# A change to a kernel

A Trainium2 kernel in raw Bass for eight cores. Each change is traced through the code before it is run; then its result is given, and at the end why.

## The inputs

From the reference program:

~~~python
kernel_name = 'mk_macaron_d1_jaxref_1024_852b52'
def setup_inputs(seed: int = 0):
    np.random.seed(seed)
    _w = jnp.asarray
    def _L0_attn_setup():
        import jax, jax.numpy as jnp
        import numpy as np
        N_HEAD = 16
        LATENT = 32
        def _rotate_half(x):
            xe = x[..., ::2]
            xo = x[..., 1::2]
            return jnp.stack((-xo, xe), axis=-1).reshape(x.shape)
        def _rope_tables(T, latent_dim, dtype):
            inv_freq = 1.0 / 10000.0 ** (jnp.arange(0, latent_dim, 2, dtype=jnp.float32) / latent_dim)
            t = jnp.arange(T, dtype=jnp.float32)
            freqs = jnp.outer(t, inv_freq)
            cos = jnp.repeat(jnp.cos(freqs), 2, axis=-1)[:, :latent_dim]
            sin = jnp.repeat(jnp.sin(freqs), 2, axis=-1)[:, :latent_dim]
            return (cos.astype(dtype), sin.astype(dtype))
        key = jax.random.key(seed)
        ks = jax.random.split(key, 14)
        C = 1024
        hd = C // N_HEAD
        L = LATENT
        s = 0.02
        return {'x': jax.random.normal(ks[0], (4, 2048, C), jnp.float32), 'c_attn_w': jax.random.normal(ks[1], (3 * C, C), jnp.float32) * s, 'c_attn_b': jnp.zeros((3 * C,), jnp.float32), 'q2l_w': jax.random.normal(ks[2], (L, hd), jnp.float32) * s, 'q2l_b': jnp.zeros((L,), jnp.float32), 'kv2l_w': jax.random.normal(ks[3], (L, hd), jnp.float32) * s, 'kv2l_b': jnp.zeros((L,), jnp.float32), 'l2o_w': jax.random.normal(ks[4], (hd, L), jnp.float32) * s, 'l2o_b': jnp.zeros((hd,), jnp.float32), 'wqk_w': jax.random.normal(ks[5], (L, L), jnp.float32) * s, 'wqk_b': jnp.zeros((L,), jnp.float32), 'cproj_w': jax.random.normal(ks[6], (C, C), jnp.float32) * s, 'cproj_b': jnp.zeros((C,), jnp.float32)}
    _L0_attn_in = _L0_attn_setup()
    def _L0_ffn_setup():
        import jax, jax.numpy as jnp
        import numpy as np
        R = 64
        key = jax.random.key(seed)
        k1, k2, k3 = jax.random.split(key, 3)
        B, S, D_IN, D_OUT = (8, 4096, 1024, 1024)
        x = jax.random.normal(k1, (B, S, D_IN), dtype=jnp.float32)
        weight = jax.random.normal(k2, (D_OUT, D_IN), dtype=jnp.float32) * (1.0 / np.sqrt(D_IN))
        disha = jax.random.normal(k3, (R, D_OUT), dtype=jnp.float32) * 0.01
        return {'x': x, 'weight': weight, 'disha': disha}
    _L0_ffn_in = _L0_ffn_setup()
    _d = {
        "L0_attn_x": _L0_attn_in["x"],
        "L0_attn_c_attn_w": _L0_attn_in["c_attn_w"],
        "L0_attn_c_attn_b": _L0_attn_in["c_attn_b"],
        "L0_attn_q2l_w": _L0_attn_in["q2l_w"],
        "L0_attn_q2l_b": _L0_attn_in["q2l_b"],
        "L0_attn_kv2l_w": _L0_attn_in["kv2l_w"],
        "L0_attn_kv2l_b": _L0_attn_in["kv2l_b"],
        "L0_attn_l2o_w": _L0_attn_in["l2o_w"],
        "L0_attn_l2o_b": _L0_attn_in["l2o_b"],
        "L0_attn_wqk_w": _L0_attn_in["wqk_w"],
        "L0_attn_wqk_b": _L0_attn_in["wqk_b"],
        "L0_attn_cproj_w": _L0_attn_in["cproj_w"],
        "L0_attn_cproj_b": _L0_attn_in["cproj_b"],
        "L0_ffn_weight": _L0_ffn_in["weight"],
        "L0_ffn_disha": _L0_ffn_in["disha"],
    }
    _x0 = _d["L0_attn_x"]
    _d["L0_attn_x"] = jax.random.normal(jax.random.fold_in(jax.random.key(seed), 1), (32, 2048, 1024), dtype=_x0.dtype)
    del _x0
    return _d
~~~

## The kernel

This version passes the check below. Parts that the changes do not touch are left out, as marked.

~~~python
import math
import numpy as np
import ml_dtypes
import contextlib
import concourse.bass as bass
import concourse.mybir as mybir
from concourse.bass_utils import run_bass_kernel_spmd
F32 = mybir.dt.float32
BF16 = mybir.dt.bfloat16
AF = mybir.ActivationFunctionType
ALU = mybir.AluOpType
AX = mybir.AxisListType
BF = ml_dtypes.bfloat16
N_CORES = 8
D = 1024
LAT = 32
T = 512
NXA = 6
NXC = 5
NX = NXA + NXC
NKV = 5
ISQL = 1.0 / math.sqrt(LAT)
EPS = 1e-5
class Counts:
    def __init__(self, known=None):
        self.known = known
        self.total = {}
        self.marks = {}
        self.seen = {}
        self.sems = {}
    def up(self, sem, key, by=1):
        self.total[sem] = self.total.get(sem, 0) + by
        self.marks[sem, key] = self.total[sem]
        return self.sems[sem], by
    def at(self, sem, key):
        return 1 if self.known is None else self.known.marks[sem, key]
    def wait_ge(self, eng, who, sem, key):
        v = self.at(sem, key)
        if self.known is not None and self.seen.get((who, sem), 0) < v:
            self.seen[who, sem] = v
            eng.wait_ge(self.sems[sem], v)
def _host_consts(seq):
    a = np.arange(0, LAT, 2, dtype=np.float32) / np.float32(LAT)
    inv = (np.float32(1.0) / (np.float32(10000.0) ** a)).astype(np.float32)
    t = np.arange(seq, dtype=np.float32)
    freqs = np.outer(t, inv).astype(np.float32)
    cos = np.repeat(np.cos(freqs), 2, axis=1)[:, :LAT]
    sin = np.repeat(np.sin(freqs), 2, axis=1)[:, :LAT]
    sgn = np.where(np.arange(LAT) % 2 == 0, 1.0, -1.0).astype(np.float32)
    cos4 = np.ascontiguousarray(np.tile(cos.T, (4, 1)))
    sin4 = np.ascontiguousarray(np.tile((sin * sgn[None, :]).T, (4, 1)))
    causal = (np.arange(128)[:, None] <= np.arange(128)[None, :]).astype(np.float32)
    ident = np.eye(128, dtype=np.float32)
    swap = ident[np.arange(128) ^ 1]
    headsum = np.zeros((128, 32), np.float32)
    for r in range(4):
        headsum[32 * r:32 * r + 32, r] = 1.0
    pick = np.zeros((128, 128), np.float32)
    pick[0] = 1.0
    pick[32] = 1.0
    consts = np.concatenate([causal, ident, swap, np.ones((128, 128), np.float32), pick, headsum], axis=1)
    return dict(cos4=cos4.astype(BF), sin4=sin4.astype(BF), consts=consts.astype(BF))
SEMS = (["pe_done", "dve_done", "act_done", "pool_done", "const_in", "small_in", "disha_in",
         "cpb_in", "rope_in", "xt_in"]
        + ["me_in%d" % i for i in range(8)] + ["w_in%d" % i for i in range(12)] + ["cp_in"]
        + ["xin%d" % i for i in range(NX)] + ["out%d" % i for i in range(NX)])
def build_program(bpc, seq):
    counted = Counts()
    _lay_down(bpc, seq, counted)
    final = Counts(counted)
    return _lay_down(bpc, seq, final)
def _ahead(n, ns):
    o = [("F1", 0, 0), ("F1", 0, 1), ("st2", 0), ("F1", 1, 0), ("F1", 1, 1),
         ("ap2", 0), ("st2", 1), ("F1", 2, 0), ("T2", 0), ("F1", 2, 1), ("ap2", 1),
         ("st2", 2), ("F1", 3, 0), ("T2", 1), ("F1", 3, 1), ("ap2", 2), ("st2", 3)]
    if n == 0:
        o += [("T2", 2), ("ap2", 3), ("T2", 3)]
        for m in range(0, 8, 2):
            o += [("QK", m), ("QK", m + 1), ("fold", 8 + m // 2), ("R", m), ("R", m + 1)] + ([("NQ",)] if m == 4 else [])
        o += [("V", 0), ("V", 1), ("NK",), ("V", 2), ("MB",), ("V", 3)]
        for m, k in enumerate([k for k in o if k[0] == "F1"]):
            o.insert(o.index(k) + 1, ("fold", m))
    else:
        o += [("V", 0), ("T2", 2), ("ap2", 3), ("V", 1), ("T2", 3)]
        o += [("QK", 0), ("QK", 1), ("R", 0), ("R", 1), ("QK", 2), ("QK", 3), ("R", 2), ("R", 3), ("QK", 4), ("QK", 5),
              ("R", 4), ("R", 5), ("NQ",), ("QK", 6), ("QK", 7), ("R", 6), ("R", 7), ("V", 2), ("V", 3),
              ("NK",), ("MB",)]
    o = [(k[0], n) + k[1:] for k in o]
    if n == 0:
        o = [("st1", 0, j) for j in range(4)] + o + [("st1", 1, j) for j in range(4) if ns > 1]
    elif n + 1 < ns:
        for j, before in enumerate([("QK", n, 2), ("QK", n, 4), ("QK", n, 6), ("V", n, 2)]):
            o.insert(o.index(before), ("st1", n + 1, j))
    return o
def _behind(n):
    o = [("CP", 0, 0), ("CP", 0, 1), ("st3", 0), ("CP", 1, 0), ("CP", 1, 1), ("ap3", 0), ("st3", 1),
         ("CP", 2, 0), ("T3", 0), ("CP", 2, 1), ("ap3", 1), ("st3", 2), ("F2", 0, 0), ("T3", 1), ("F2", 0, 1),
         ("CP", 3, 0), ("CP", 3, 1), ("ap3", 2), ("st3", 3), ("F2", 1, 0), ("T3", 2), ("F2", 1, 1), ("ap3", 3),
         ("F2", 2, 0), ("T3", 3), ("F2", 2, 1), ("F2", 3, 0), ("F2", 3, 1)]
    return [(k[0], n) + k[1:] for k in o]
TENSOR = {"F1": 8, "QK": 8, "V": 8, "F2": 8, "CP": 5, "R": 3, "T2": 4, "T3": 4, "NQ": 1, "NK": 1, "CF": 3, "CE": 12}
VECTOR = {"st1": 6, "st2": 6, "st3": 6, "ap2": 3, "ap3": 3, "F1": 3, "QK": 6, "V": 3, "CP": 3, "F2": 3,
          "NQ": 3, "NK": 4, "MB": 2, "CF": 3, "CE": 6}
PARTS = {"F1": 4, "QK": 4, "V": 4, "F2": 4, "CP": 2}
def _last(n):
    o = []
    for j in range(4):
        o += [("CP", n, j, 0), ("CP", n, j, 1)] + ([("ap3", n, j - 1)] if j else []) + [("st3", n, j)]
        o += [("T3", n, 0)] if j == 2 else []
    o += [("F2", n, 0, 0), ("T3", n, 1), ("F2", n, 0, 1), ("ap3", n, 3)]
    for j in range(1, 4):
        o += [("F2", n, j, 0)] + ([("T3", n, j + 1)] if j < 3 else []) + [("F2", n, j, 1)]
    return o
def _project():
    return [("CF", 0, g, h) for g in range(4) for h in range(2)] + [("CE", 0, 0), ("CE", 0, 1)]
def _split(o):
    out = []
    for k in o:
        n = PARTS.get(k[0], 1)
        out += [("part", k, p, n) for p in range(n - 1)] + [k]
    return out
def _tensor(k):
    u = k[1] if k[0] == "part" else k
    return TENSOR.get(u[0], 0) / PARTS.get(u[0], 1)
def _vector(k):
    return VECTOR.get(k[0], 0)
def _cost(k):
    return _tensor(k) + 0.5 * _vector(k)
# ... lines 129 to 141 left out
def _behind_of(s, nt, ns):
    if s == ns:
        return [ns - 1]
    if nt < 3:
        return [s - 1] if s >= 1 else []
    t = s % nt
    late = [] if t == 0 else [s - 2, s - 1] if t == nt - 1 else [s - 2]
    return [n for n in late if n >= 0]
def _plan(s, bpc, seq):
    nt = seq // T
    ns = bpc * nt
    def nchunks(m):
        return 4 * (m % nt) + 4
# ... lines 155 to 158 left out
    if s < 0:
        return fill
    held = [("mask", s - 1, 4 * nchunks(s - 1) - 1), ("PV", s - 1, 4 * nchunks(s - 1) - 1), ("end", s - 1, 3)]
    if s == ns:
        return held + [("rinv", s - 1, 3), ("ymul", s - 1, 3)] + fill
# ... lines 164 to 171 left out
    def take(upto, tensor=999, vector=999):
        nonlocal done, i
        while i < len(fill) and done + _cost(fill[i]) / 2 <= upto and tensor > 0 and vector > 0:
            done += _cost(fill[i])
            tensor -= _tensor(fill[i])
            vector -= _vector(fill[i])
            o.append(fill[i])
            i += 1
# ... lines 180 to 183 left out
    for c in range(4 * n):
# ... lines 185 to 192 left out
        if c > 0:
# ... lines 194 to 198 left out
            if c % n == 2 and c > n:
                o.append(("ymul", s, c // n - 1))
        o += [("mask", s, c)] if c + 1 < 4 * n else []
        take(upto)
    return o + fill[i:]
def _lay_down(bpc, seq, K):
    NT = seq // T
    NS = bpc * NT
    NSUB = 4 * NS
    nc = bass.Bass("TRN2", target_bir_lowering=False)
    def dram(name, shape, dt=F32, kind="ExternalInput"):
        return nc.dram_tensor(name, shape, dt, kind=kind).ap()
# ... lines 211 to 218 left out
    NSM = 256 + 192 + 256 + 48 + 8
# ... lines 220 to 225 left out
    def sb(name, shape, dt):
        return st.enter_context(nc.sbuf_tensor(name, shape, dt))
# ... lines 228 to 244 left out
    PT = sb("PT", [128, 3 * 4 * T], BF16)
# ... lines 246 to 270 left out
    PS = st.enter_context(nc.psum_tensor("PS", [128, 4096], F32))
    PSB = PS.bitcast(BF16)
    causal, ident, swap = consts[:, 0:128], consts[:, 128:256], consts[:, 256:384]
    ones, pick, headsum = consts[:, 384:512], consts[:, 512:640], consts[:, 640:672]
    ROPE = ((smalls[:, 0:128], smalls[:, 128:256]), (ident, swap))
# ... lines 276 to 284 left out
    y4 = y_sb.ap().rearrange("p (b g t) -> p b g t", b=3, g=4)
    PT4 = PT.ap().rearrange("p (b r t) -> p b r t", b=3, r=4)
    disha = lnT2.bitcast(F32)
    PS3 = PS.ap().rearrange("p (b w) -> p b w", b=8)
# ... lines 289 to 306 left out
    def bank(i, hi=512):
        return PS[:, 512 * i:512 * i + hi]
    def xa(i, lo=0, hi=1024):
        s = i % NXA
        return x_sb[:, 1024 * s + lo:1024 * s + hi]
    def xc(i, lo=0, hi=1024):
        s = NXA + i % NXC
        return x_sb[:, 1024 * s + lo:1024 * s + hi]
    for s in SEMS:
        K.sems[s] = st.enter_context(nc.semaphore(s))
    plan = [k for s in range(-1, NS + 1) for k in _plan(s, bpc, seq)]
    CHUNKS = [(k[1], k[2]) for k in plan if k[0] == "PV"]
    chunk_no = {k: i for i, k in enumerate(CHUNKS)}
    APPLY = [k for k in plan if k[0] in ("ap2", "ap3")]
    apply_no = {k: i for i, k in enumerate(APPLY)}
    def nchunk(n):
        return 4 * (n % NT) + 4
    step_of = {k: s for s in range(-1, NS + 1) for k in _plan(s, bpc, seq)}
    last_s = {k[1]: k for k in plan if k[0] in ("S", "SA", "SB")}
    def copier(what, n):
        s = step_of[what, n, 0]
        return ("act", "act_done") if s < 0 or s >= NS or s % NT < 2 else ("dve", "dve_done")
    def emptied(k):
        if k[0] in ("T2", "T3"):
            return copier(k[0], k[1])[1], ("ev",) + k
        return "act_done" if k[0] == "R" else "dve_done", ("ev",) + k
    UNITS = [k for k in plan if k[0] in ("F1", "T2", "CP", "T3", "QK", "R", "NQ", "NK", "MB", "V", "F2", "CF", "CE")]
    unit_no = {k: i for i, k in enumerate(UNITS)}
    def dense(k):
        return 6 + unit_no[k] % 2
    def sync_prog(sy):
        def part(i):
            n, j = divmod(i, 4)
            b, t = divmod(n, NT)
            return b, slice(T * t + 128 * j, T * t + 128 * j + 128)
        def load_x(i):
            b, rows = part(i)
            sy.dma_start(out=xa(i), in_=d_x[b, rows, :]).then_inc(*K.up("xin%d" % (i % NXA), i, 16))
        def load_rope(n):
            t = n % NT
            for dst, src in ((cos_sb, d_cos4), (sin_sb, d_sin4)):
                sy.dma_start(out=dst[:], in_=src[:, T * t:T * t + T]).then_inc(*K.up("rope_in", n, 16))
# ... lines 349 to 361 left out
        for i in range(4, min(NXA, NSUB)):
            K.wait_ge(sy, "sync", "dve_done", ("me", i - 3))
            load_x(i)
        K.wait_ge(sy, "sync", "pe_done", ("fold", 0))
        sy.dma_start(out=cpb[0:1, 0:1024], in_=d_cpb).then_inc(*K.up("cpb_in", 0, 16))
        def keep_x1(i):
            K.wait_ge(sy, "sync", "dve_done", ("ev", "F1", i // 4, i % 4, 1))
            sy.dma_start(out=x1_d[i], in_=xa(i)).then_inc(*K.up("out%d" % (i % NXA), i, 16))
        def next_x(i):
            if i + NXA < NSUB:
                K.wait_ge(sy, "sync", "out%d" % (i % NXA), i)
                K.wait_ge(sy, "sync", "dve_done", ("ap2", i // 4, i % 4))
                load_x(i + NXA)
        def load_x1(i):
            s = NXA + i % NXC
            if i >= NXC:
                K.wait_ge(sy, "sync", "out%d" % s, i - NXC)
            else:
                K.wait_ge(sy, "sync", "dve_done", ("me", min(7, s - 3)))
            K.wait_ge(sy, "sync", "out%d" % (i % NXA), i)
            sy.dma_start(out=xc(i), in_=x1_d[i]).then_inc(*K.up("xin%d" % s, i, 16))
        def store(i):
            b, rows = part(i)
            K.wait_ge(sy, "sync", "dve_done", ("ev", "F2", i // 4, i % 4, 1))
            sy.dma_start(out=d_out[b, rows, :], in_=xc(i)).then_inc(*K.up("out%d" % (NXA + i % NXC), i, 16))
        for k in plan:
            if k[0] == "F1" and k[3] == 1:
                keep_x1(4 * k[1] + k[2])
            elif k[0] == "ap2":
                i = 4 * k[1] + k[2]
                next_x(i)
                if i < NXC:
                    load_x1(i)
            elif k[0] == "F2" and k[3] == 1:
                i = 4 * k[1] + k[2]
                if 0 < i and i - 1 + NXC < NSUB:
                    load_x1(i - 1 + NXC)
                store(i)
            elif k[0] == "QK" and k[2] == 7 and k[1] + 1 < NS:
                K.wait_ge(sy, "sync", "dve_done", ("ev", "QK", k[1], 7))
                load_rope(k[1] + 1)
        for j in range(min(NXC, NSUB)):
            K.marks["out%d" % (NXA + j), "last"] = K.total["out%d" % (NXA + j)]
            K.wait_ge(sy, "sync", "out%d" % (NXA + j), "last")
    def pool_prog(pool):
        pool.memset(mhalf[:], -0.5).then_inc(*K.up("pool_done", "const"))
        pool.memset(phalf[:], 0.5).then_inc(*K.up("pool_done", "const"))
        def load_xT(n):
            b, t = divmod(n, NT)
            if n > 0:
                K.wait_ge(pool, "pool", "pe_done", ("F1", n - 1, 3, 1))
            for h in range(2):
                pool.dma_start(out=xT3[:, 4 * h:4 * h + 4, :],
                               in_=d_xT[b, 512 * h:512 * h + 512, T * t:T * t + T].rearrange(
                                   "(d p) t -> p d t", p=128)).then_inc(*K.up("xt_in", n, 16))
        def rstd(what, n, j):
            i = 4 * (int(what[2]) - 1) + j
            f = 4.0 if what == "st1" else 1.0
            K.wait_ge(pool, "pool", "dve_done", (what, n, j))
            pool.tensor_scalar(vv[:, i:i + 1], mv[:, 2 * i + 1:2 * i + 2], f, f * EPS, ALU.mult,
                               ALU.add).then_inc(*K.up("pool_done", ("vv", what, n, j)))
            K.wait_ge(pool, "pool", "pool_done", ("vv", what, n, j))
            pool.tensor_tensor(rs[:, i:i + 1], vv[:, i:i + 1], mhalf[:], ALU.pow).then_inc(
                *K.up("pool_done", ("rs", what, n, j)))
        def square(n, m):
            K.wait_ge(pool, "pool", "act_done", ("ev", "R", n, m))
            if m >= 4:
                K.wait_ge(pool, "pool", "pe_done", ("NQ", n))
            elif n > 0:
                K.wait_ge(pool, "pool", "pe_done", ("NK", n - 1))
            src = qk_dst(n, m)
            pool.tensor_tensor(sq_sb[:, T * (m % 4):T * (m % 4) + T], src, src, ALU.mult).then_inc(
                *K.up("pool_done", ("sq", n, m)))
        def bound(n):
            K.wait_ge(pool, "pool", "dve_done", ("ev", "MB", n))
            pool.tensor_tensor(mroot[:], mx[:], phalf[:], ALU.pow).then_inc(*K.up("pool_done", ("mroot", n)))
            K.wait_ge(pool, "pool", "pool_done", ("mroot", n))
            if n >= 2:
                K.wait_ge(pool, "pool", "act_done", ("exp", n - 2, 4 * nchunk(n - 2) - 1))
            pool.tensor_scalar(bexp[:, 4 * (n % 2):4 * (n % 2) + 4], mroot[:], -1.0, None,
                               ALU.mult).then_inc(*K.up("pool_done", ("bexp", n)))
        def load_slab(k):
            src = d_wattn[128 * k:128 * k + 128, :] if k < 24 else d_cpT[128 * (k - 24):128 * (k - 24) + 128, :]
            pool.dma_start(out=slab(k), in_=src).then_inc(
                *K.up("w_in%d" % (k // 2) if k < 24 else "cp_in", ("slab", k // 2), 16))
        load_xT(0)
        K.wait_ge(pool, "pool", "me_in5", 0)
        for k in range(24):
            load_slab(k)
        for k in plan:
            if k[0] in ("st1", "st2", "st3"):
                rstd(*k)
            elif k == ("fold", 0, 8):
                for i in range(24, 32):
                    load_slab(i)
            elif k[0] == "R":
                square(*k[1:])
            elif k[0] == "MB":
                bound(k[1])
            elif k[0] == "F1" and k[2:] == (3, 1) and k[1] + 1 < NS:
                load_xT(k[1] + 1)
    def parts_of(what):
        return {"S": (0, 4), "SA": (0, 2), "SB": (2, 4)}[what]
    def exp_of(what, n, i):
        half = what == "SA" and ("SA", n, i) in step_of
        return "act_done", ("expA" if half else "exp", n, i)
    def qk_dst(n, m):
        if m < 4:
            return q_sb[:, 2048 * (n % 2) + T * m:2048 * (n % 2) + T * m + T]
        return k_sb[:, 2048 * (n % NKV) + T * (m - 4):2048 * (n % NKV) + T * (m - 4) + T]
    def pe_prog(pe):
        def share(k, p, n):
            return range(8 * p // n, 8 * (p + 1) // n), start_unit(k) if p == 0 else dense(k)
        def start_unit(k):
            u = unit_no[k]
            if u >= 2:
                K.wait_ge(pe, "pe", *emptied(UNITS[u - 2]))
            return dense(k)
        def f1(n, j, h, p=3, of=4):
            ds, bk = share(("F1", n, j, h), p, of)
            K.wait_ge(pe, "pe", "xt_in", n)
            for d in ds:
                if n == 0:
                    K.wait_ge(pe, "pe", "dve_done", ("me", d))
                mm = pe.matmul(bank(bk), xT3[:, d, 128 * j:128 * j + 128],
                               me_w[:, 1024 * d + 512 * h:1024 * d + 512 * h + 512],
                               start=(d == 0), stop=(d == 7))
            if p == of - 1:
                mm.then_inc(*K.up("pe_done", ("F1", n, j, h)))
        def turn(what, n, j):
            bk = start_unit((what, n, j))
            ap = ("ap" + what[1], n, j)
            p = apply_no[ap] % 2
            K.wait_ge(pe, "pe", "dve_done", ap)
            for d in range(8):
                mm = pe.transpose(PSB4[:, bk, d, :], ln_sb[:, 1024 * p + 128 * d:1024 * p + 128 * d + 128], ident)
            mm.then_inc(*K.up("pe_done", (what, n, j)))
        def qk(n, m, p=3, of=4):
            ds, bk = share(("QK", n, m), p, of)
            for j in range(4):
                K.wait_ge(pe, "pe", *emptied(("T2", n, j)))
            if n == 0:
                K.wait_ge(pe, "pe", "act_done", ("fold", m))
            for d in ds:
                mm = pe.matmul(bank(bk), wqk_w[:, 1024 * d + 128 * m:1024 * d + 128 * m + 128],
                               lnT2_3[:, d, :], start=(d == 0), stop=(d == 7))
            if p == of - 1:
                mm.then_inc(*K.up("pe_done", ("QK", n, m)))
        def rope(n, m):
            bk = start_unit(("R", n, m))
            K.wait_ge(pe, "pe", "dve_done", ("ev", "QK", n, m))
            for i, src in enumerate((u_sb, w_sb)):
                mm = pe.matmul(bank(bk), ROPE[m // 4][i], src[:, T * (m % 2):T * (m % 2) + T],
                               start=(i == 0), stop=(i == 1))
            mm.then_inc(*K.up("pe_done", ("R", n, m)))
        def norms(what, n):
            bk = start_unit((what, n))
            K.wait_ge(pe, "pe", "pool_done", ("sq", n, 3 if what == "NQ" else 7))
            for g in range(4):
                mm = pe.matmul(PS[32 * g:32 * g + 32, 512 * bk:512 * bk + 512], headsum,
                               sq_sb[:, T * g:T * g + T], start=True, stop=True, tile_position=(0, 32 * g))
            mm.then_inc(*K.up("pe_done", (what, n)))
        def spread(n):
            bk = start_unit(("MB", n))
            K.wait_ge(pe, "pe", "dve_done", ("diag", n))
            pe.matmul(bank(bk, 128), ones, diag[:], start=True, stop=True).then_inc(*K.up("pe_done", ("MB", n)))
        def value(n, j, p=3, of=4):
            ds, bk = share(("V", n, j), p, of)
            K.wait_ge(pe, "pe", *emptied(("T2", n, j)))
            if n == 0:
                K.wait_ge(pe, "pe", "act_done", ("fold", 11))
            for d in ds:
                mm = pe.matmul(bank(bk), lnT2_3[:, d, 128 * j:128 * j + 128], wv_w[:, 512 * d:512 * d + 512],
                               start=(d == 0), stop=(d == 7))
            if p == of - 1:
                mm.then_inc(*K.up("pe_done", ("V", n, j)))
        def project(n, j, h, p=1, of=2):
            gs, bk = ((0, 1) if p == 0 else (2, 3)), start_unit(("CP", n, j, h)) if p == 0 else dense(("CP", n, j, h))
            K.wait_ge(pe, "pe", "dve_done", ("y", n, 3))
            if p == 0:
                pe.matmul(bank(bk), pick[0:64, :], c_eff[:, 512 * h:512 * h + 512], start=True, stop=False)
            for g in gs:
                mm = pe.matmul(bank(bk), y4[:, n % 3, g, 128 * j:128 * j + 128],
                               cp_w[:, 1024 * g + 512 * h:1024 * g + 512 * h + 512], start=False, stop=(g == 3))
            if p == of - 1:
                mm.then_inc(*K.up("pe_done", ("CP", n, j, h)))
        def f2(n, j, h, p=3, of=4):
            ds, bk = share(("F2", n, j, h), p, of)
            K.wait_ge(pe, "pe", *emptied(("T3", n, j)))
            for d in ds:
                mm = pe.matmul(bank(bk), lnT3_4[:, j % 2, d, :],
                               me_w[:, 1024 * d + 512 * h:1024 * d + 512 * h + 512],
                               start=(d == 0), stop=(d == 7))
            if p == of - 1:
                mm.then_inc(*K.up("pe_done", ("F2", n, j, h)))
        def scores(what, n, i):
            t = n % NT
            g, c = divmod(i, nchunk(n))
            off = max(0, 128 * (c - 4 * t))
            kt = (n - t + c // 4) % NKV
            e = chunk_no[n, i]
            if i == 0:
                K.wait_ge(pe, "pe", "act_done", ("ev", "R", n, 7))
            if e > 0:
                K.wait_ge(pe, "pe", *exp_of(what, *CHUNKS[e - 1]))
            for r in range(*parts_of(what)):
                mm = pe.matmul(PS[:, 512 * r + off:512 * r + 512],
                               k_sb[32 * r:32 * r + 32, 2048 * kt + T * g + 128 * (c % 4):
                                    2048 * kt + T * g + 128 * (c % 4) + 128],
                               q_sb[32 * r:32 * r + 32, 2048 * (n % 2) + T * g + off:2048 * (n % 2) + T * g + T],
                               start=True, stop=True, tile_position=(32 * r, 0))
            mm.then_inc(*K.up("pe_done", (what, n, i)))
        def values(n, i):
            t = n % NT
            g, c = divmod(i, nchunk(n))
            off = max(0, 128 * (c - 4 * t))
            kt = (n - t + c // 4) % NKV
            e = chunk_no[n, i]
            if c >= 4 * t:
                K.wait_ge(pe, "pe", "dve_done", ("mask", n, i))
                K.wait_ge(pe, "pe", "dve_done", ("ev", "V", n, c - 4 * t))
            else:
                K.wait_ge(pe, "pe", "act_done", ("exp", n, i))
            if c == 0 and e > 0:
                b = CHUNKS[e - 1]
                K.wait_ge(pe, "pe", "act_done", ("ln", b[0], b[1] // nchunk(b[0])))
                K.wait_ge(pe, "pe", "dve_done", ("yraw", b[0], b[1] // nchunk(b[0])))
            first, last = c == 0, c == nchunk(n) - 1
            for r in range(4):
                pe.matmul(PS[32 * r:32 * r + 32, 2048 + off:2560],
                          v_sb[:, 2048 * kt + 512 * (c % 4) + 128 * g + 32 * r:
                               2048 * kt + 512 * (c % 4) + 128 * g + 32 * r + 32],
                          PT4[:, e % 3, r, off:], start=first, stop=last, tile_position=(0, 32 * r))
            for r in range(4):
                mm = pe.matmul(PS[32 * r:32 * r + 32, 2560 + off:3072], ones[:, 0:32], PT4[:, e % 3, r, off:],
                               start=first, stop=last, tile_position=(0, 32 * r))
            mm.then_inc(*K.up("pe_done", ("PV", n, i)))
        def fold(f):
            bk = 2 + 2 * (f % 2)
            K.wait_ge(pe, "pe", "w_in%d" % f, ("slab", f))
            if f >= 2:
                K.wait_ge(pe, "pe", "act_done", ("fold", f - 2))
            else:
                K.wait_ge(pe, "pe", "dve_done", "biases")
            for k in (2 * f, 2 * f + 1):
                for c in range(8):
                    mm = pe.matmul(PS[:, 512 * (bk + k % 2) + 64 * c:512 * (bk + k % 2) + 64 * c + 64],
                                   slab(k)[:, 128 * c:128 * c + 128], bd_q if k < 8 else bd_kv, start=True, stop=True)
            mm.then_inc(*K.up("pe_done", ("fold", f)))
        def fold_cp(n, g, h):
            bk = start_unit(("CF", n, g, h))
            K.wait_ge(pe, "pe", "cp_in", ("slab", 15))
            for o in range(2):
                mm = pe.matmul(PS[64 * o:64 * o + 64, 512 * bk:512 * bk + 512], bd_l2o,
                               slab(24 + 2 * g + o)[:, 512 * h:512 * h + 512], start=True, stop=True,
                               tile_position=(0, 64 * o))
            mm.then_inc(*K.up("pe_done", ("CF", n, g, h)))
        def const_row(n, h):
            bk = start_unit(("CE", n, h))
            row = PS[0:1, 512 * bk:512 * bk + 512]
            for k in range(8):
                pe.matmul(row, l2ob8[:, k:k + 1], slab(24 + k)[:, 512 * h:512 * h + 512], start=(k == 0), stop=False)
            for g in range(4):
                K.wait_ge(pe, "pe", "dve_done", ("ev", "CF", n, g, h))
                mm = pe.matmul(row, bv4[:, g:g + 1], cp_w[:, 1024 * g + 512 * h:1024 * g + 512 * h + 512],
                               start=False, stop=(g == 3))
            mm.then_inc(*K.up("pe_done", ("CE", n, h)))
        DENSE = {"F1": f1, "QK": qk, "V": value, "F2": f2, "CP": project}
        K.wait_ge(pe, "pe", "const_in", 0)
        for c in range(8):
            K.wait_ge(pe, "pe", "act_done", ("mecast", c))
            for h in range(2):
                mm = pe.matmul(bank(h), ones, me_w[:, 1024 * c + 512 * h:1024 * c + 512 * h + 512],
# ... lines 635 to 640 left out
        for k in plan:
# ... lines 642 to 649 left out
            elif k[0] in ("T2", "T3"):
                turn(*k)
            elif k[0] == "QK":
                qk(*k[1:])
            elif k[0] == "R":
                rope(*k[1:])
            elif k[0] in ("NQ", "NK"):
                norms(*k)
            elif k[0] == "MB":
# ... lines 659 to 663 left out
            elif k[0] == "F2":
                f2(*k[1:])
            elif k[0] == "fold":
                fold(k[2])
            elif k[0] == "CF":
                fold_cp(*k[1:])
            elif k[0] == "CE":
                const_row(*k[1:])
    def turn_copy(eng, who, what, n, j):
        bk = dense((what, n, j))
        K.wait_ge(eng, who, "pe_done", (what, n, j))
        if what == "T2":
            if n > 0:
                K.wait_ge(eng, who, "pe_done", ("QK", n - 1, 7))
                K.wait_ge(eng, who, "pe_done", ("V", n - 1, 3))
            dst = lnT2_3[:, :, 128 * j:128 * j + 128]
# ... lines 680 to 685 left out
        if who == "act":
            eng.activation(dst, PSB4[:, bk, :, :], AF.Copy).then_inc(*K.up("act_done", ("ev", what, n, j)))
        else:
            eng.tensor_copy(dst, PSB4[:, bk, :, :]).then_inc(*K.up("dve_done", ("ev", what, n, j)))
    def fold_dst(f):
        if f < 8:
            return wqk3[:, :, 128 * f:128 * f + 128].rearrange("p d (o w) -> p o d w", o=2)
        return wv3[:, :, 128 * (f - 8):128 * (f - 8) + 128].rearrange("p d (o w) -> p o d w", o=2)
    def fold_src(f):
        bk = 2 + 2 * (f % 2)
        return PS3[:, bk:bk + 2, :].rearrange("p o (d w) -> p o d w", d=8)
    def dve_prog(dve):
# ... lines 698 to 717 left out
        def apply(what, n, j):
            i = 4 * n + j
            col = 4 * (int(what[2]) - 1) + j
            a = apply_no[what, n, j]
            K.wait_ge(dve, "dve", "pool_done", ("rs", "st" + what[2], n, j))
            if a >= 2:
                b = APPLY[a - 2]
                K.wait_ge(dve, "dve", "pe_done", ("T" + b[0][2], b[1], b[2]))
            dve.tensor_scalar(ln_sb[:, 1024 * (a % 2):1024 * (a % 2) + 1024], (xc if what == "ap3" else xa)(i), mv[:, 2 * col:2 * col + 1],
                              rs[:, col:col + 1], ALU.subtract, ALU.mult).then_inc(*K.up("dve_done", (what, n, j)))
        def f1_add(n, j, h):
            i = 4 * n + j
            k = ("F1", n, j, h)
            K.wait_ge(dve, "dve", "pe_done", k)
            K.wait_ge(dve, "dve", "pool_done", ("rs", "st1", n, j))
            x = xa(i, 512 * h, 512 * h + 512)
            dve.scalar_tensor_tensor(x, bank(dense(k)), rs[:, j:j + 1], x, ALU.mult, ALU.add).then_inc(
                *K.up("dve_done", ("ev",) + k))
        def cp_add(n, j, h):
            k = ("CP", n, j, h)
            K.wait_ge(dve, "dve", "pe_done", k)
            i = 4 * n + j
            K.wait_ge(dve, "dve", "xin%d" % (NXA + i % NXC), i)
            x = xc(i, 512 * h, 512 * h + 512)
            dve.tensor_tensor(x, bank(dense(k)), x, ALU.add).then_inc(*K.up("dve_done", ("ev",) + k))
        def f2_add(n, j, h):
            k = ("F2", n, j, h)
            K.wait_ge(dve, "dve", "pe_done", k)
            K.wait_ge(dve, "dve", "dve_done", ("ap3", n, j))
            x = xc(4 * n + j, 512 * h, 512 * h + 512)
            dve.scalar_tensor_tensor(x, bank(dense(k)), 0.5, x, ALU.mult, ALU.add).then_inc(
                *K.up("dve_done", ("ev",) + k))
        def rotate(n, m):
            k = ("QK", n, m)
            p = T * (m % 2)
            K.wait_ge(dve, "dve", "pe_done", k)
            K.wait_ge(dve, "dve", "rope_in", n)
            if m >= 2:
                K.wait_ge(dve, "dve", "pe_done", ("R", n, m - 2))
            elif n > 0:
                K.wait_ge(dve, "dve", "pe_done", ("R", n - 1, m + 6))
            for dst, tab in ((u_sb, cos_sb), (w_sb, sin_sb)):
                dve.scalar_tensor_tensor(dst[:, p:p + T], bank(dense(k)), bqk[:, m:m + 1], tab[:],
                                         ALU.add, ALU.mult).then_inc(*K.up("dve_done", ("ev",) + k))
        def norm_max(what, n):
            k = (what, n)
            K.wait_ge(dve, "dve", "pe_done", k)
            if n > 0:
                K.wait_ge(dve, "dve", "dve_done", ("diag", n - 1))
            dve.reduce_max((nq if what == "NQ" else nk)[:], bank(dense(k)), axis=AX.X).then_inc(
                *K.up("dve_done", ("ev",) + k))
            if what == "NK":
                K.wait_ge(dve, "dve", "dve_done", ("ev",) + k)
                if n % NT == 0:
                    dve.tensor_scalar(kmax[:], nk[:], 1e-15, None, ALU.max).then_inc(*K.up("dve_done", ("kmax", n)))
                else:
                    dve.tensor_tensor(kmax[:], kmax[:], nk[:], ALU.max).then_inc(*K.up("dve_done", ("kmax", n)))
                K.wait_ge(dve, "dve", "dve_done", ("kmax", n))
                dve.scalar_tensor_tensor(prod[:], nq[:], 1e-15, kmax[:], ALU.max, ALU.mult).then_inc(
                    *K.up("dve_done", ("prod", n)))
                if n > 0:
                    K.wait_ge(dve, "dve", "pe_done", ("MB", n - 1))
                K.wait_ge(dve, "dve", "dve_done", ("prod", n))
                dve.tensor_scalar(diag[:], ident, prod[:, 0:1], None, ALU.mult).then_inc(
                    *K.up("dve_done", ("diag", n)))
        def head_max(n):
            k = ("MB", n)
            K.wait_ge(dve, "dve", "pe_done", k)
            if n > 0:
                K.wait_ge(dve, "dve", "pool_done", ("mroot", n - 1))
            src = bank(dense(k), 128).rearrange("p (g w) -> p g w", g=4)[:, :, 0:4]
            dve.reduce_max(mx[:], src, axis=AX.X).then_inc(*K.up("dve_done", ("ev",) + k))
        def value_copy(n, j):
            k = ("V", n, j)
            K.wait_ge(dve, "dve", "pe_done", k)
            if n >= 2:
                K.wait_ge(dve, "dve", "pe_done", ("PV", n - 2, 4 * nchunk(n - 2) - 1))
            dst = v_sb[:, 2048 * (n % NKV) + 512 * j:2048 * (n % NKV) + 512 * j + 512]
            dve.tensor_copy(dst, bank(dense(k))).then_inc(*K.up("dve_done", ("ev",) + k))
        def mask(n, i):
            c = i % nchunk(n) - 4 * (n % NT)
            if c >= 0:
                e = chunk_no[n, i]
                sq = PT4[:, e % 3, :, 128 * c:128 * c + 128]
                K.wait_ge(dve, "dve", "act_done", ("exp", n, i))
                dve.tensor_tensor(sq, sq, causal.unsqueeze(1).to_broadcast([128, 4, 128]), ALU.mult).then_inc(
                    *K.up("dve_done", ("mask", n, i)))
        def y_copy(n, g):
            K.wait_ge(dve, "dve", "pe_done", ("PV", n, (g + 1) * nchunk(n) - 1))
            K.wait_ge(dve, "dve", "dve_done", ("y", n, g - 1) if g else ("y", n - 1, 3) if n else "smalls")
            dve.tensor_copy(yraw[:], bank(4)).then_inc(*K.up("dve_done", ("yraw", n, g)))
        def y_scale(n, g):
            K.wait_ge(dve, "dve", "act_done", ("rinv", n, g))
            K.wait_ge(dve, "dve", "dve_done", ("yraw", n, g))
            if n >= 3:
                K.wait_ge(dve, "dve", "pe_done", ("CP", n - 3, 3, 1))
            dve.tensor_tensor(y4[:, n % 3, g, :], yraw[:], r_sb[:], ALU.mult).then_inc(
                *K.up("dve_done", ("y", n, g)))
        def fold_cp(n, g, h):
            k = ("CF", n, g, h)
            K.wait_ge(dve, "dve", "pe_done", k)
            dve.tensor_copy(cp_w[:, 1024 * g + 512 * h:1024 * g + 512 * h + 512], bank(dense(k))).then_inc(
                *K.up("dve_done", ("ev",) + k))
        def const_row(n, h):
            k = ("CE", n, h)
            K.wait_ge(dve, "dve", "pe_done", k)
            K.wait_ge(dve, "dve", "cpb_in", 0)
            row = cpb[0:1, 512 * h:512 * h + 512]
            hi = c_eff[0:1, 512 * h:512 * h + 512]
            dve.tensor_tensor(row, PS[0:1, 512 * dense(k):512 * dense(k) + 512], row, ALU.add).then_inc(
                *K.up("dve_done", ("ev",) + k))
            K.wait_ge(dve, "dve", "dve_done", ("ev",) + k)
            dve.tensor_copy(hi, row).then_inc(*K.up("dve_done", ("chi", h)))
            K.wait_ge(dve, "dve", "dve_done", ("chi", h))
            dve.tensor_tensor(c_eff[32:33, 512 * h:512 * h + 512], row, hi, ALU.subtract).then_inc(
                *K.up("dve_done", ("clo", h)))
        K.wait_ge(dve, "dve", "disha_in", 0)
        for c in range(8):
            K.wait_ge(dve, "dve", "me_in%d" % c, 0)
            m = x_sb[:, 1024 * (3 + c):1024 * (4 + c)]
            dve.tensor_tensor(m, m, disha[:, 0:1024], ALU.add).then_inc(*K.up("dve_done", ("mesum", c)))
        K.wait_ge(dve, "dve", "small_in", 0)
        dve.tensor_copy(smalls[:, 0:512], yraw[:]).then_inc(*K.up("dve_done", "smalls"))
        dve.tensor_copy(smalls[:, 512:NSM], r_sb[:, 0:NSM - 512]).then_inc(*K.up("dve_done", "smalls"))
        dve.tensor_scalar(wqkb[:], bias3[:, 2:3], ISQL, None, ALU.mult).then_inc(*K.up("dve_done", "wqkb"))
        dve.memset(c_eff[:], 0.0).then_inc(*K.up("dve_done", "czero"))
        K.wait_ge(dve, "dve", "pe_done", "biases")
        for r in range(4):
            row = slice(32 * r, 32 * r + 32)
            dve.tensor_scalar(bqk[row, 0:4], PS[row, 1024 + r:1024 + 16:4], bias3[row, 0:1], None,
                              ALU.add).then_inc(*K.up("dve_done", "biases"))
            dve.tensor_scalar(bqk[row, 4:8], PS[row, 1536 + 16 + r:1536 + 32:4], bias3[row, 1:2], None,
                              ALU.add).then_inc(*K.up("dve_done", "biases"))
            dve.tensor_scalar(bv4[row, :], PS[row, 1536 + 32 + r:1536 + 48:4], bias3[row, 1:2], None,
                              ALU.add).then_inc(*K.up("dve_done", "biases"))
        K.wait_ge(dve, "dve", "pe_done", "mesum")
        for c in range(8):
            m = x_sb[:, 1024 * (3 + c):1024 * (4 + c)]
            K.wait_ge(dve, "dve", "act_done", ("mecast", c))
            dve.scalar_tensor_tensor(me_w[:, 1024 * c:1024 * c + 1024], PS[:, 0:1024], -1.0 / D, m,
                                     ALU.mult, ALU.add).then_inc(*K.up("dve_done", ("me", c)))
        for k in plan:
            if k[0] in ("st1", "st2", "st3"):
                stats(*k)
            elif k[0] in ("ap2", "ap3"):
                apply(*k)
            elif k[0] == "F1":
                f1_add(*k[1:])
            elif k[0] in ("T2", "T3"):
                if copier(*k[0:2])[0] == "dve":
                    turn_copy(dve, "dve", *k)
            elif k[0] == "QK":
                rotate(*k[1:])
            elif k[0] in ("NQ", "NK"):
                norm_max(*k)
            elif k[0] == "MB":
                head_max(k[1])
            elif k[0] == "V":
                value_copy(*k[1:])
            elif k[0] == "CP":
                cp_add(*k[1:])
            elif k[0] == "F2":
                f2_add(*k[1:])
            elif k[0] == "mask":
                mask(*k[1:])
            elif k[0] == "end":
                y_copy(*k[1:])
            elif k[0] == "ymul":
                y_scale(*k[1:])
            elif k[0] == "CF":
                fold_cp(*k[1:])
            elif k[0] == "CE":
                const_row(*k[1:])
    def act_prog(act):
        def probs(what, n, i):
            t = n % NT
            g, c = divmod(i, nchunk(n))
            off = max(0, 128 * (c - 4 * t))
            e = chunk_no[n, i]
            K.wait_ge(act, "act", "pe_done", (what, n, i))
            if i == 0:
                K.wait_ge(act, "act", "pool_done", ("bexp", n))
            if e >= 3:
                K.wait_ge(act, "act", "pe_done", ("PV",) + CHUNKS[e - 3])
            b = 4 * (n % 2) + g
            lo, hi = parts_of(what)
            act.activation(PT4[:, e % 3, lo:hi, off:], PS3[:, lo:hi, off:], AF.Exp, bias=bexp[:, b:b + 1]).then_inc(
                *K.up("act_done", ("expA" if what == "SA" else "exp", n, i)))
        def logarithm(n, g):
            K.wait_ge(act, "act", "pe_done", ("PV", n, (g + 1) * nchunk(n) - 1))
            K.wait_ge(act, "act", "dve_done", ("y", n, g - 1) if g else ("y", n - 1, 3) if n else "smalls")
            act.activation(r_sb[:], bank(5), AF.Ln).then_inc(*K.up("act_done", ("ln", n, g)))
        def inverse(n, g):
            K.wait_ge(act, "act", "act_done", ("ln", n, g))
            act.activation(r_sb[:], r_sb[:], AF.Exp, scale=-1.0).then_inc(*K.up("act_done", ("rinv", n, g)))
        def keep(n, m):
            k = ("R", n, m)
            K.wait_ge(act, "act", "pe_done", k)
            if n >= 2:
                K.wait_ge(act, "act", "pe_done", last_s[n - 2])
            if m < 4:
                act.activation(qk_dst(n, m), bank(dense(k)), AF.Identity, bias=wqkb[:, 0:1], scale=ISQL).then_inc(
                    *K.up("act_done", ("ev",) + k))
            else:
                act.activation(qk_dst(n, m), bank(dense(k)), AF.Copy).then_inc(*K.up("act_done", ("ev",) + k))
        def fold(f):
            K.wait_ge(act, "act", "pe_done", ("fold", f))
            act.activation(fold_dst(f), fold_src(f), AF.Copy).then_inc(*K.up("act_done", ("fold", f)))
        for c in range(8):
            K.wait_ge(act, "act", "dve_done", ("mesum", c))
            act.activation(me_w[:, 1024 * c:1024 * c + 1024], x_sb[:, 1024 * (3 + c):1024 * (4 + c)],
                           AF.Copy).then_inc(*K.up("act_done", ("mecast", c)))
        for k in plan:
            if k[0] in ("S", "SA", "SB"):
# ... lines 932 to 939 left out
            elif k[0] == "rinv":
                inverse(*k[1:])
            elif k[0] == "fold":
                fold(k[2])
    with nc.Block() as blk:
        blk.sync(sync_prog)
# ... lines 946 to 951 left out
def _prep_shared(inputs, seq):
    f = lambda k: np.asarray(inputs["L0_" + k], dtype=np.float32)
    q2l, kv2l, l2o, wqk = f("attn_q2l_w"), f("attn_kv2l_w"), f("attn_l2o_w"), f("attn_wqk_w")
    def blocks(m, k):
        out = np.zeros((m.shape[0] * k, m.shape[1] * k), np.float32)
        for i in range(k):
            out[m.shape[0] * i:m.shape[0] * (i + 1), m.shape[1] * i:m.shape[1] * (i + 1)] = m
        return out
    def rows(m):
        out = np.zeros((128, m.shape[1]), np.float32)
        out[0:m.shape[0]] = m
        return out
    wq = blocks(np.ascontiguousarray(wqk.T), 4)
    smalls = np.concatenate([
        wq, wq[np.arange(128) ^ 1], blocks(q2l.T, 2), blocks(kv2l.T, 2), blocks(l2o, 2),
        rows(np.tile(q2l.T, (1, 4))), rows(np.tile(kv2l.T, (1, 4))),
        rows(f("attn_c_attn_b").reshape(48, 64).T),
        np.tile(f("attn_l2o_b"), 16).reshape(8, 128).T], axis=1)
    bias3 = np.stack([np.tile(f("attn_q2l_b"), 4), np.tile(f("attn_kv2l_b"), 4),
                      np.tile(f("attn_wqk_b"), 4)], axis=1)
# ... lines 972 to 995 left out
def kernel(**inputs):
    return run(inputs, bpc=4, seq=2048, n_cores=8)
~~~

## The check

Each version is built for the chip and then run in the instruction-level simulator with its race detector on. The run must end, and the outputs must be finite and agree with the reference within bounds. A version can fail by a data race, a semaphore race, a deadlock, NaN or inf, wrong values, a read of memory that it has not written, or a refusal by the build. The simulator fills memory that was never written with NaN and refuses most reads of bytes that still belong to an earlier tile.

## Change 1, to the kernel above

~~~diff
--- before.py
+++ after.py
@@ -423,6 +423,14 @@
             K.wait_ge(pool, "pool", "pool_done", ("vv", what, n, j))
             pool.tensor_tensor(rs[:, i:i + 1], vv[:, i:i + 1], mhalf[:], ALU.pow).then_inc(
                 *K.up("pool_done", ("rs", what, n, j)))
+        def mask(n, i):
+            c = i % nchunk(n) - 4 * (n % NT)
+            if c >= 0:
+                e = chunk_no[n, i]
+                sq = PT4[:, e % 3, :, 128 * c:128 * c + 128]
+                K.wait_ge(pool, "pool", "act_done", ("exp", n, i))
+                pool.tensor_tensor(sq, sq, causal.unsqueeze(1).to_broadcast([128, 4, 128]), ALU.mult).then_inc(
+                    *K.up("pool_done", ("mask", n, i)))
         def square(n, m):
             K.wait_ge(pool, "pool", "act_done", ("ev", "R", n, m))
             if m >= 4:
@@ -451,6 +459,8 @@
         for k in plan:
             if k[0] in ("st1", "st2", "st3"):
                 rstd(*k)
+            elif k[0] == "mask":
+                mask(*k[1:])
             elif k == ("fold", 0, 8):
                 for i in range(24, 32):
                     load_slab(i)
@@ -578,7 +588,7 @@
             kt = (n - t + c // 4) % NKV
             e = chunk_no[n, i]
             if c >= 4 * t:
-                K.wait_ge(pe, "pe", "dve_done", ("mask", n, i))
+                K.wait_ge(pe, "pe", "pool_done", ("mask", n, i))
                 K.wait_ge(pe, "pe", "dve_done", ("ev", "V", n, c - 4 * t))
             else:
                 K.wait_ge(pe, "pe", "act_done", ("exp", n, i))
@@ -794,14 +804,6 @@
                 K.wait_ge(dve, "dve", "pe_done", ("PV", n - 2, 4 * nchunk(n - 2) - 1))
             dst = v_sb[:, 2048 * (n % NKV) + 512 * j:2048 * (n % NKV) + 512 * j + 512]
             dve.tensor_copy(dst, bank(dense(k))).then_inc(*K.up("dve_done", ("ev",) + k))
-        def mask(n, i):
-            c = i % nchunk(n) - 4 * (n % NT)
-            if c >= 0:
-                e = chunk_no[n, i]
-                sq = PT4[:, e % 3, :, 128 * c:128 * c + 128]
-                K.wait_ge(dve, "dve", "act_done", ("exp", n, i))
-                dve.tensor_tensor(sq, sq, causal.unsqueeze(1).to_broadcast([128, 4, 128]), ALU.mult).then_inc(
-                    *K.up("dve_done", ("mask", n, i)))
         def y_copy(n, g):
             K.wait_ge(dve, "dve", "pe_done", ("PV", n, (g + 1) * nchunk(n) - 1))
             K.wait_ge(dve, "dve", "dve_done", ("y", n, g - 1) if g else ("y", n - 1, 3) if n else "smalls")
@@ -878,8 +880,6 @@
                 cp_add(*k[1:])
             elif k[0] == "F2":
                 f2_add(*k[1:])
-            elif k[0] == "mask":
-                mask(*k[1:])
             elif k[0] == "end":
                 y_copy(*k[1:])
             elif k[0] == "ymul":
~~~

### Trace

1. Hunks in order.
 - Pool gains `mask(n, i)`: in-place multiply of a PT square by `causal`, waiting on `act_done` and raising `pool_done`.
 - The Pool loop dispatches `"mask"`.
 - PE `values` waits on `pool_done` instead of `dve_done` for `("mask", n, i)`.
 - DVE loses the function.
 - DVE loses its dispatch.

 No buffer, bank or shape changes.

2. Names and operands. `chunk_no`, `nchunk`, `PT4`, `causal` and `NT` all belong to `_lay_down`, so the Pool closure sees them. The square is `PT4[:, e % 3, :, 128*c:128*c+128]`, [128, 4, 128] bf16 in SBUF. PT is an `sb(...)` tensor, so the Trainium skill's rule that GpSimd cannot touch PSUM is not met. The second input is a step-0 broadcast over a free dim, with dim 0 still the partitions. Pool already multiplies bf16 tensors in `square`. Each Q7 core handles its own 16 partitions, and in the mask no Q7 core reads a partition that another Q7 core wrote.

3. Who writes `causal` before Pool's first read? The constants arrive under `const_in`, and Pool never waits on it. But PE begins with `K.wait_ge(pe, "pe", "const_in", 0)`; S(0,0) follows, `probs` waits on its `pe_done`, and the mask waits on `("exp", 0, 0)`. That chain closes it.

4. PT slot trips with nt=4.
 - n=0, i=0: nchunk 4, c=0, e=0, slot 0, columns 0..127. Exp 0, then mask, then PV 0.
 - i=3: slot 0 again, c=3, columns 384..511. `probs` waits for `("PV",) + CHUNKS[e-3]`, which is PV 0, itself behind mask 0.
 - Middle, n=2, i=8: nchunk 12, t=2, c=8-8=0, so it masks; i=7 gives c=-1 and issues nothing. PE tests `c >= 4*t`, 8 >= 8, the same set.
 - Last, n=15, i=63: nchunk 16, c=15-12=3; it lies in `held` of step 16, before its PV.

 With a split S, the awaited key `exp` is the SB half, issued after SA on ACT; the skill gives that queue as strict FIFO.

5. Semaphore counts. `pool_done` is raised only by Pool, and both passes of `Counts` walk the same Pool program, so each mark includes the added increments. `rstd`, `square` and `bound` marks shift, and their waiters look them up by key. Within one mask no later Pool instruction needs its result. The former `("mask", ...)` mark on `dve_done` has no remaining printed reader; parts of `stats`, `turn_copy` and `act_prog` are left out.

6. Can Pool's new blocking close a cycle? Pool walks `plan` like the other engines. Mask(s,c) needs exp, from an S that DVE's mask also needed by that position. That exp needs `bexp(n)`, R and earlier PVs. `bexp(15)` comes from MB in the preceding step, hence before every mask of n=15. `bound(n)` waits for the last exp of n-2, from step n-2. Behind a mask wait `rstd`, `square` and `load_xT`; their consumers are later plan keys. `load_xT(n+1)` waits on F1(n,3,1) at that same key, and F1 does not need a later mask. The exact interleave in `_plan` and `_weave` is partly left out, but PV(c) likely already follows mask(c) there for the DVE version. No backward edge appears in the printed waits.

7. PE used to learn DVE's progress from each mask. What does PE touch that depended on it? Units 6 and 7 use `emptied(...)`; banks 4 and 5 wait for `ln` and `yraw`; `turn` waits on its apply; V slots wait on `("ev", "V", ...)`. Off-diagonal PVs read older V tiles, whose copies PE awaited at those tiles' own diagonals.
 The weak one is `project`, reading `c_eff` and `cp_w` with only `("y", n, 3)`. CE and CF belong to tile 0's `_project` work; `y(0,3)` comes after them only if the plan sets it so. Is it? `const_row` on PE waits for CF itself, and CE occupies units 6/7: a later CP unit's `start_unit` waits for the DVE evacuation of the unit two back. For the last copy `clo`, y(0,3) is after tile 0's last PV, held to step 1; the CE fill line is unseen, and the y wait, unchanged, carries it if CE is in step 0.

8. DVE used to learn ACT's progress. `value_copy` names PV(n-2, last); slot n%5 held tile n-5, whose batch ends by n-2. `y_scale` names `rinv` and CP(n-3). `rotate` names R. `y_copy` names PV and y. DVE-side T2 copies name QK and V. `seen` is rebuilt, so a wait previously elided by a mask wait is now emitted. ACT's `r_sb` rewrite names y explicitly.

9. Values. Multiplying by 0 or 1 gives the same bf16 result on either engine.

10. Weighing. The riskiest access is Pool's in-place write to PT between exp and PV; it is closed by `K.wait_ge(pool, "pool", "act_done", ("exp", n, i))` and PE's `pool_done` wait, with slot reuse closed by PV e-3. Residual doubt sits in the unseen order around `c_eff`. The forecast is a pass.

Verdict before the run: it passes the check (chance of passing: 92 in 100).

### Result

The version deadlocked.

~~~text
DeadlockException: Deadlock detected!
simulate(): machine quiescent with 5 timeline(s) still parked — deadlock:
  Core 0: PE waits for PL, PL waits for PE.
  Core 0: PE is stuck at I-7770 (EventSemaphore, just before kernel.py:601): pool_done (Sem103) is 206 and must be >= 208. PL I-22159 (TensorTensor, kernel.py:441) would add 1, but comes 1 instruction after I-22158, where PL is stuck; 595 more instructions would add to it.
  Core 0: PL is stuck at I-22158 (EventSemaphore, just before kernel.py:441): pe_done (Sem100) is 519 and must be >= 526. PE I-7778 (Matmult, kernel.py:606) would add 1, but comes 8 instructions after I-7770, where PE is stuck; 1728 more instructions would add to it.
  Core 0: DVE is stuck at I-1569 (EventSemaphore, just before kernel.py:758): pe_done (Sem100) is 519 and must be >= 521. PE I-7778 (Matmult, kernel.py:606) would add 1, but comes 8 instructions after I-7770, where PE is stuck; 1728 more instructions would add to it.
  Core 0: SP is stuck at I-221 (EventSemaphore, just before kernel.py:386): dve_done (Sem101) is 476 and must be >= 484. DVE I-1570 (TensorScalarPtr, kernel.py:758) would add 1, but comes 1 instruction after I-1569, where DVE is stuck; 1277 more instructions would add to it.
  Core 0: ACT is stuck at I-20053 (EventSemaphore, just before kernel.py:922): pe_done (Sem100) is 519 and must be >= 522. PE I-7778 (Matmult, kernel.py:606) would add 1, but comes 8 instructions after I-7770, where PE is stuck; 1728 more instructions would add to it.
~~~

## Trying a fix

PE is stuck in `values` on the mask's `pool_done` mark: 206, 208 needed. The next increment, 207, is the `square` where Pool is stuck at kernel.py:441, on `pe_done` 526 against 519. That is its `("NQ", n)` wait for m >= 4. `_ahead` lists R4 and R5 before NQ, yet Pool issues `square(n, 4)` at R4's key. Fill is interleaved with chunks, so a mask and its PV can fall between. Pool then holds 208, the mask, behind the square; PE holds NQ behind that PV. Change 1 set it off by queueing masks on Pool; DVE never waited there. `square(n, 5)` has the same forward wait. The repair must issue both no earlier than NQ's key. Dropping the wait would let them overwrite `sq_sb` columns that NQ reads.

~~~diff
--- before.py
+++ after.py
@@ -465,6 +465,9 @@
                 for i in range(24, 32):
                     load_slab(i)
-            elif k[0] == "R":
+            elif k[0] == "R" and k[2] not in (4, 5):
                 square(*k[1:])
+            elif k[0] == "NQ":
+                for m in (4, 5):
+                    square(k[1], m)
             elif k[0] == "MB":
                 bound(k[1])
~~~

Masks between R4 and NQ no longer sit behind a Pool wait for NQ. Squares 4 and 5 now follow square 3 and precede square 6, for n == 0 as well, so the `sq` 3 and 7 marks still cover what NQ and NK read, and the number of increments is unchanged. Every other printed Pool wait names an earlier or equal plan key. The remaining risk is an ordering in left-out lines that DVE's masks used to carry, or a race that the deadlock hid. Chance of passing: 90 in 100.

The patched version passed the check.

The run confirms that, with squares 4 and 5 issued at NQ's key, the program ends and its outputs agree (the patched version was not run on a chip). The patch cures the fault and keeps the masks on Pool. It gives up no overlap of those squares with NQ, since they awaited NQ anyway. "The repair must issue both no earlier than NQ's key" is too strong: separate `sq_sb` columns for them would remove the wait. No other forward wait shows in Pool's printed lines.

## Why change 1 failed

An in-order queue may not wait for an event whose producer first needs later work of that queue. Before the change Pool's early wait for NQ was harmless: the masks stood on DVE's queue, so PE could finish the PVs on the way to NQ without Pool. The same waits would hang a chip: the Trainium skill's page "Debugging Trainium Hangs" names an unsatisfiable set of semaphore waits as a cause.

The trace in hindsight. The forecast was wrong at step 6. It asked what a blocked mask holds up ("Behind a mask wait `rstd`, `square` and `load_xT`") and what the mask itself awaits, but never what a `square` ahead of the mask on Pool's queue waits for. Of Pool's own waits it examined those of `bound` and `load_xT`, then declared "No backward edge appears in the printed waits."

The `if m >= 4` wait in `square` was printed, and so was the list that `_ahead` builds. `_plan` spreads the fill between chunks through `take(upto)`, with masks among them, so a mask between R4 and NQ was a visible possibility. That a PV already followed its mask in the plan proved enough only while no mask stood behind a wait for something that PE issues after that PV.

Step 7's remark on `c_eff` stayed conditional and was never closed; the patched version passed with those lines untouched, which gives that doubt no support. The counts in steps 4 and 5 hold.

To carry over. When work moves to another in-order queue, check every wait already on that queue ahead of the moved instruction, and ask whether the engine that must satisfy it needs the moved work, directly or through other engines, at an earlier place in its own order.
